# Recommender head: embedding gather, averaged top-layer weights, sigmoid probability per sample

A Trainium2 kernel in raw Bass, and a series of changes to it. Each change is traced through the code, then its result is given.

The kernel averages the top layer over its outputs, so each sample needs only one dot product per table row plus a dense term. Indices at the last row are handled by one precomputed coefficient per table; the others are packed into sortable keys, and the vector engine picks 8 per partition per round with `max` and `match_replace`. In each round the gpsimd engine gathers the picked rows into one of four `got` slots, the tensor engine transposes them and multiplies them by `w_blk`, the scalar engine copies the transposes out of PSUM, and the vector engine masks and sums the result into `acc`. Round 0 is written out and the other rounds run in a loop with `If` guards on the runtime count `n`. Semaphores order the engines, `vec` counts the vector engine's own steps, and the scalar engine applies the final Sigmoid once `acc_ready` is raised.

## The inputs

The reference program's inputs, by name, type and shape:

~~~text
r_dense_features: float32 [2048, 13]
r_sparse_features: int32 [2048, 26]
L0_rec_tables: float32 [26, 12500, 64]
L0_rec_W_bot: float32 [13, 64]
L0_rec_b_bot: float32 [64]
L0_rec_W_top: float32 [1728, 256]
L0_rec_b_top: float32 [256]
~~~

## The kernel

This version passes the check below.

~~~python
from contextlib import ExitStack
import concourse.bass as bass
from concourse import mybir
P = 128
F32 = mybir.dt.float32
I32 = mybir.dt.int32
U32 = mybir.dt.uint32
ALU = mybir.AluOpType
ACT = mybir.ActivationFunctionType
AX = mybir.AxisListType
SLOTS = 8
RING = 4
ROW_BITS = 14
J_BITS = 5
def recommender_head(nc, dense, sparse, tables, w_bot_t, b_bot, w_top, b_top, out):
    T, VOCAB, D = tables.shape
    B, NF = dense.shape
    NTOP = w_top.shape[1]
    J = B // P
    L = J * T
    MAX_ROUNDS = L // SLOTS
    LAST = VOCAB - 1
    PAIRS = SLOTS // 2
    TP = T // 2
    DC = NF + 1
    assert B % P == 0 and D == 64 and T % 2 == 0 and L % SLOTS == 0
    assert VOCAB < 1 << ROW_BITS and J < 1 << J_BITS
    assert T << (ROW_BITS + J_BITS) <= 1 << 24
    assert MAX_ROUNDS % RING == 0
    table_rows = tables.rearrange("t v d -> (t v) d")
    with ExitStack() as ctx:
        def sb(name, shape, dt=F32):
            return ctx.enter_context(nc.sbuf_tensor(name, shape, dt))
        def psum(name, shape):
            return ctx.enter_context(nc.psum_tensor(name, shape, F32))
        def sem(name):
            return ctx.enter_context(nc.semaphore(name))
        idx = sb("idx", [P, L], I32)
        dense_sb = sb("dense_sb", [P, J, NF])
        wt_sb = sb("wt_sb", [P, TP, NTOP])
        wd_sb = sb("wd_sb", [D, NTOP])
        last_rows = sb("last_rows", [T, D])
        wbot_sb = sb("wbot_sb", [D, DC])
        btop_sb = sb("btop_sb", [D, NTOP // D])
        iota_t16k = sb("iota_t16k", [P, J, T])
        iota_j1 = sb("iota_j1", [P, J, T])
        iota_t = sb("iota_t", [P, SLOTS, T])
        iota_j = sb("iota_j", [P, J, SLOTS])
        iota_row = sb("iota_row", [P, P])
        iota_col = sb("iota_col", [P, 1])
        ident = sb("ident", [P, P])
        shift = sb("shift", [P, 2, 2, D])
        ones = sb("ones", [D, P])
        key_base = sb("key_base", [P, L])
        wrap = sb("wrap", [P, L])
        row = sb("row", [P, L])
        key_all = sb("key_all", [P, L])
        keys = sb("keys", [P, L])
        at_last = sb("at_last", [P, L])
        n_last = sb("n_last", [P, 1])
        n_min = sb("n_min", [1, 1])
        n_int = sb("n_int", [1, 1], I32)
        n_rounds = sb("n_rounds", [1, 1], I32)
        top = sb("top", [P, RING, SLOTS])
        code = sb("code", [P, RING, SLOTS], I32)
        tab_row = sb("tab_row", [P, RING, SLOTS], I32)
        tab = sb("tab", [P, RING, SLOTS], I32)
        jj = sb("jj", [P, RING, SLOTS], I32)
        flat = sb("flat", [P, RING, SLOTS], U32)
        got = sb("got", [P, RING, SLOTS, D])
        got_t = sb("got_t", [P, 2, PAIRS, P])
        is_tab = sb("is_tab", [P, SLOTS, T])
        picked = sb("picked", [P, SLOTS, T])
        dots = sb("dots", [P, SLOTS])
        is_j = sb("is_j", [P, J, SLOTS])
        by_j = sb("by_j", [P, J, SLOTS])
        round_sum = sb("round_sum", [P, J])
        acc = sb("acc", [P, J])
        wsum = sb("wsum", [P, TP])
        wdsum = sb("wdsum", [D, 1])
        w_blk = sb("w_blk", [P, 2, T])
        w_dense = sb("w_dense", [D, 1])
        bsum = sb("bsum", [D, 1])
        prods = sb("prods", [D, T + DC])
        coef = sb("coef", [P, T + DC])
        last_part = sb("last_part", [P, J, T])
        dense_part = sb("dense_part", [P, J, NF])
        last_sum = sb("last_sum", [P, J])
        dense_sum = sb("dense_sum", [P, J])
        warm = sb("warm", [1, 1])
        prob = sb("prob", [P, J])
        ps_turn = psum("ps_turn", [P, 2, PAIRS, P])
        ps_dots = psum("ps_dots", [P, 2, 512])
        ps_misc = psum("ps_misc", [P, 4, 512])
        idx_in = sem("idx_in")
        weights_in = sem("weights_in")
        small_in = sem("small_in")
        iotas_ready = sem("iotas_ready")
        vec = sem("vec")
        consts_ready = sem("consts_ready")
        keys_ready = sem("keys_ready")
        count_turned = sem("count_turned")
        count_ready = sem("count_ready")
        wsum_ready = sem("wsum_ready")
        w_moved = sem("w_moved")
        w_ready = sem("w_ready")
        rows_turned = sem("rows_turned")
        prods_ready = sem("prods_ready")
        coef_ready = sem("coef_ready")
        flat_ready = sem("flat_ready")
        gathered = [sem(f"gathered{b}") for b in range(RING)]
        turned = sem("turned")
        copied = sem("copied")
        scored = sem("scored")
        used = sem("used")
        acc_ready = sem("acc_ready")
        prob_ready = sem("prob_ready")
        stored = sem("stored")
        block = ctx.enter_context(nc.Block())
        @block.sync
        def _(sp):
            sp.dma_start(idx[:, :], sparse.rearrange("(p j) t -> p (j t)", p=P)).then_inc(idx_in, 16)
            sp.dma_start(wt_sb[:, :, :], w_top[0:T * D, :].rearrange("(c q) n -> q c n", q=P)).then_inc(weights_in, 16)
            sp.dma_start(wd_sb[:, :], w_top[T * D:T * D + D, :]).then_inc(weights_in, 16)
            sp.wait_ge(prob_ready, 1)
            sp.dma_start(out.rearrange("(p j) -> p j", p=P), prob[:, :]).then_inc(stored, 16)
            sp.wait_ge(stored, 16)
        @block.gpsimd
        def _(pool):
            pool.iota(iota_t16k[:, :, :], [[0, J], [1, T]], base=0,
                      channel_multiplier=0, allow_small_or_imprecise_dtypes=True).then_inc(iotas_ready, 1)
            pool.iota(iota_j1[:, :, :], [[1, J], [0, T]], base=1, channel_multiplier=0,
                      allow_small_or_imprecise_dtypes=True).then_inc(iotas_ready, 1)
            pool.iota(iota_t[:, :, :], [[0, SLOTS], [1, T]], base=0, channel_multiplier=0,
                      allow_small_or_imprecise_dtypes=True).then_inc(iotas_ready, 1)
            pool.iota(iota_j[:, :, :], [[1, J], [0, SLOTS]], base=1, channel_multiplier=0,
                      allow_small_or_imprecise_dtypes=True).then_inc(iotas_ready, 1)
            pool.iota(iota_row[:, :], [[1, P]], base=0, channel_multiplier=0,
                      allow_small_or_imprecise_dtypes=True).then_inc(iotas_ready, 1)
            pool.iota(iota_col[:, :], [[0, 1]], base=0, channel_multiplier=1,
                      allow_small_or_imprecise_dtypes=True).then_inc(iotas_ready, 1)
            due = pool.alloc_register("due")
            pool.reg_mov(due, 1)
            def gather(b):
                pool.wait_ge(flat_ready, due)
                pool.reg_add(due, due, 1)
                for s in range(SLOTS):
                    pool.indirect_dma_start(
                        got[:, b, s, :], None, table_rows,
                        bass.IndirectOffsetOnAxis(ap=flat[:, b, s:s + 1], axis=0),
                    ).then_inc(gathered[b], 16)
            gather(0)
            pool.wait_ge(count_ready, 1)
            n = pool.value_load(n_rounds[0:1, 0:1], min_val=0, max_val=MAX_ROUNDS)
            with pool.Fori(0, MAX_ROUNDS // RING) as i:
                for h in range(1, RING + 1):
                    with pool.If(i * RING + h < n):
                        gather(h % RING)
        @block.scalar
        def _(act):
            act.dma_start(dense_sb[:, :, :], dense.rearrange("(p j) f -> p j f", p=P)).then_inc(small_in, 16)
            act.dma_start(last_rows[:, :], tables[:, LAST, :]).then_inc(small_in, 16)
            act.dma_start(wbot_sb[:, 0:NF], w_bot_t).then_inc(small_in, 16)
            act.dma_start(wbot_sb[:, NF:DC], b_bot.rearrange("(d o) -> d o", o=1)).then_inc(small_in, 16)
            act.dma_start(btop_sb[:, :], b_top.rearrange("(d n) -> d n", d=D)).then_inc(small_in, 16)
            act.wait_ge(consts_ready, 1)
            act.activation(warm[:, :], warm[:, :], ACT.Sigmoid)
            def copy_turned(r, q):
                act.wait_ge(turned, r + 1)
                if not isinstance(r, int):
                    act.wait_ge(scored, r - 1)
                act.activation(got_t[:, q, :, :], ps_turn[:, q, :, :], ACT.Copy).then_inc(copied, 1)
            copy_turned(0, 0)
            act.wait_ge(count_ready, 1)
            n = act.value_load(n_rounds[0:1, 0:1], min_val=0, max_val=MAX_ROUNDS)
            with act.Fori(0, MAX_ROUNDS // RING) as i:
                for h in range(1, RING + 1):
                    with act.If(i * RING + h < n):
                        copy_turned(i * RING + h, h % 2)
            act.wait_ge(acc_ready, 1)
            act.activation(prob[:, :], acc[:, :], ACT.Sigmoid).then_inc(prob_ready, 1)
        @block.tensor
        def _(pe):
            pe.wait_ge(consts_ready, 1)
            pe.wait_ge(keys_ready, 1)
            pe.transpose(ps_misc[0:1, 0, 0:P], n_last[:, :], ident[:, :]).then_inc(count_turned, 1)
            pe.wait_ge(small_in, 16 * 5)
            pe.transpose(ps_misc[0:D, 1, 0:T], last_rows[:, :], ident[0:T, 0:T]).then_inc(rows_turned, 1)
            pe.wait_ge(wsum_ready, 1)
            pe.matmul(ps_misc[:, 2, 0:TP], shift[:, 0, :, :], wsum[:, :], start=True, stop=True)
            pe.matmul(ps_misc[:, 2, TP:2 * TP], shift[:, 1, :, :], wsum[:, :], start=True, stop=True).then_inc(w_moved, 1)
            pe.wait_ge(prods_ready, 1)
            pe.matmul(ps_misc[:, 3, 0:T + DC], ones[:, :], prods[:, :], start=True, stop=True).then_inc(coef_ready, 1)
            def multiply(r, b, q, nth):
                pe.wait_ge(gathered[b], SLOTS * 16 * nth)
                for k in range(PAIRS):
                    mm = pe.transpose(ps_turn[:, q, k, :], got[:, b, 2 * k:2 * k + 2, :], ident[:, :])
                mm.then_inc(turned, 1)
                pe.wait_ge(copied, r + 1)
                if not isinstance(r, int):
                    pe.wait_ge(used, r - 1)
                for k in range(PAIRS):
                    mm = pe.matmul(ps_dots[:, q, 2 * T * k:2 * T * (k + 1)], got_t[:, q, k, :], w_blk[:, :, :],
                                   start=True, stop=True)
                mm.then_inc(scored, 1)
            pe.wait_ge(w_ready, 1)
            multiply(0, 0, 0, 1)
            pe.wait_ge(count_ready, 1)
            n = pe.value_load(n_rounds[0:1, 0:1], min_val=0, max_val=MAX_ROUNDS)
            with pe.Fori(0, MAX_ROUNDS // RING) as i:
                for h in range(1, RING + 1):
                    with pe.If(i * RING + h < n):
                        multiply(i * RING + h, h % RING, h % 2, i + 1 + h // RING)
        @block.vector
        def _(v):
            steps = [0]
            def done():
                return steps[0]
            def count(ins):
                steps[0] += 1
                return ins
            v.memset(ones[:, :], 1.0).then_inc(vec, 1)
            v.memset(w_blk[:, :, :], 0.0).then_inc(vec, 1)
            v.wait_ge(iotas_ready, 6)
            v.tensor_scalar(iota_j1[:, :, :], iota_j1[:, :, :], 1.0 / (1 << J_BITS), None, ALU.mult).then_inc(vec, 1)
            v.tensor_scalar(ident[:, :], iota_row[:, :], iota_col[:, :], None, ALU.is_equal).then_inc(vec, 1)
            v.wait_ge(vec, 4)
            v.scalar_tensor_tensor(out=key_base[:, :], in0=iota_t16k[:, :, :].rearrange("p j t -> p (j t)"), scalar=float(1 << ROW_BITS),
                                   in1=iota_j1[:, :, :].rearrange("p j t -> p (j t)"), op0=ALU.mult, op1=ALU.add).then_inc(vec, 1)
            for o in range(2):
                for m in range(2):
                    ins = v.tensor_copy(shift[:, o, m, :], ident[:, o * D:(o + 1) * D])
                    ins.then_inc(vec, 1)
            v.memset(warm[:, :], 1.0).then_inc(consts_ready, 1)
            v.wait_ge(idx_in, 16)
            v.tensor_scalar(wrap[:, :], idx[:, :], 0.0, float(VOCAB), ALU.is_lt, ALU.mult).then_inc(vec, 1)
            v.wait_ge(vec, 10)
            v.tensor_tensor(row[:, :], wrap[:, :], idx[:, :], ALU.add).then_inc(vec, 1)
            v.wait_ge(vec, 11)
            v.scalar_tensor_tensor(out=key_all[:, :], in0=row[:, :], scalar=0.0, in1=key_base[:, :],
                                   op0=ALU.max, op1=ALU.add).then_inc(vec, 1)
            v.wait_ge(vec, 12)
            v.scalar_tensor_tensor(out=keys[:, :], in0=row[:, :], scalar=float(LAST), in1=key_all[:, :],
                                   op0=ALU.is_lt, op1=ALU.mult).then_inc(vec, 1)
            PRE = 13
            def pick(before, b):
                v.max(top[:, b, :], keys[:, :]).then_inc(vec, 1)
                v.wait_ge(vec, before + 1)
                v.tensor_scalar(code[:, b, :], top[:, b, :], float(1 << J_BITS), None, ALU.mult).then_inc(vec, 1)
                v.match_replace(keys[:, :], top[:, b, :], keys[:, :], 0.0).then_inc(vec, 1)
                v.wait_ge(vec, before + 2)
                v.tensor_scalar(tab_row[:, b, :], code[:, b, :], J_BITS, None, ALU.logical_shift_right).then_inc(vec, 1)
                v.tensor_scalar(tab[:, b, :], code[:, b, :], ROW_BITS + J_BITS, None, ALU.logical_shift_right).then_inc(vec, 1)
                v.tensor_scalar(jj[:, b, :], code[:, b, :], (1 << J_BITS) - 1, None, ALU.bitwise_and).then_inc(vec, 1)
                v.wait_ge(vec, before + 5)
                v.scalar_tensor_tensor(out=flat[:, b, :], in0=tab[:, b, :], scalar=float(VOCAB - (1 << ROW_BITS)),
                                       in1=tab_row[:, b, :], op0=ALU.mult, op1=ALU.add).then_inc(flat_ready, 1)
            NPICK = 6
            def masks(b):
                v.tensor_tensor(is_tab[:, :, :], tab[:, b, :, None].broadcast_to([P, SLOTS, T]), iota_t[:, :, :],
                                ALU.is_equal).then_inc(vec, 1)
                v.tensor_tensor(is_j[:, :, :], jj[:, b, None, :].broadcast_to([P, J, SLOTS]), iota_j[:, :, :],
                                ALU.is_equal).then_inc(vec, 1)
            def add_up(r, before, q):
                v.wait_ge(vec, before)
                v.wait_ge(scored, r + 1)
                v.tensor_tensor(picked[:, :, :], is_tab[:, :, :],
                                ps_dots[:, q, 0:SLOTS * T].rearrange("p (s t) -> p s t", s=SLOTS),
                                ALU.mult).then_inc(used, 1)
                v.wait_ge(used, r + 1)
                v.tensor_reduce(dots[:, :], picked[:, :, :], AX.X, ALU.add).then_inc(vec, 1)
                v.wait_ge(vec, before + 1)
                v.tensor_tensor(by_j[:, :, :], is_j[:, :, :], dots[:, None, :].broadcast_to([P, J, SLOTS]),
                                ALU.mult).then_inc(vec, 1)
                v.wait_ge(vec, before + 2)
                v.tensor_reduce(round_sum[:, :], by_j[:, :, :], AX.X, ALU.add).then_inc(vec, 1)
                v.wait_ge(vec, before + 3)
                v.tensor_tensor(acc[:, :], acc[:, :], round_sum[:, :], ALU.add).then_inc(vec, 1)
            NMASK, NADD = 2, 4
            NROUND = NMASK + NPICK + NADD
            v.wait_ge(vec, PRE)
            pick(PRE, 0)
            base = PRE + NPICK
            v.tensor_scalar(at_last[:, :], row[:, :], float(LAST), 0.0, ALU.is_ge, ALU.add,
                            accum_out=n_last[:, :]).then_inc(keys_ready, 1)
            v.wait_ge(vec, base)
            pick(base, 1)
            base += NPICK
            v.wait_ge(count_turned, 1)
            v.tensor_reduce(n_min[:, :], ps_misc[0:1, 0, 0:P], AX.X, ALU.min).then_inc(vec, 1)
            v.wait_ge(vec, base + 1)
            v.tensor_scalar(n_int[:, :], n_min[:, :], -1.0, float(L + SLOTS - 1), ALU.mult, ALU.add).then_inc(vec, 1)
            v.wait_ge(vec, base + 2)
            v.tensor_scalar(n_rounds[:, :], n_int[:, :], SLOTS.bit_length() - 1, None,
                            ALU.logical_shift_right).then_inc(count_ready, 1)
            base += 2
            v.wait_ge(weights_in, 32)
            v.tensor_reduce(wsum[:, :], wt_sb[:, :, :], AX.X, ALU.add).then_inc(wsum_ready, 1)
            v.tensor_reduce(wdsum[:, :], wd_sb[:, :], AX.X, ALU.add).then_inc(vec, 1)
            v.wait_ge(small_in, 16 * 5)
            v.tensor_reduce(bsum[:, :], btop_sb[:, :], AX.X, ALU.add).then_inc(vec, 1)
            v.wait_ge(vec, base + 1)
            v.tensor_scalar(w_dense[:, :], wdsum[:, :], 1.0 / NTOP, None, ALU.mult).then_inc(vec, 1)
            v.wait_ge(w_moved, 1)
            moved = ps_misc[:, 2, 0:T].rearrange("p (o c) -> p c o", o=2)
            v.tensor_scalar(w_blk[0:D, 0, :].rearrange("p (c o) -> p c o", o=2), moved[0:D, :, :], 1.0 / NTOP, None, ALU.mult).then_inc(vec, 1)
            v.tensor_scalar(w_blk[D:P, 1, :].rearrange("p (c o) -> p c o", o=2), moved[D:P, :, :], 1.0 / NTOP, None, ALU.mult).then_inc(w_ready, 1)
            v.wait_ge(rows_turned, 1)
            v.wait_ge(vec, base + 4)
            v.tensor_tensor(prods[:, 0:T], w_blk[0:D, 0, :], ps_misc[0:D, 1, 0:T], ALU.mult).then_inc(vec, 1)
            v.tensor_scalar(prods[:, T:T + DC], wbot_sb[:, :], w_dense[:, :], None, ALU.mult).then_inc(vec, 1)
            v.wait_ge(vec, base + 6)
            v.scalar_tensor_tensor(out=prods[:, T + NF:T + DC], in0=bsum[:, :], scalar=1.0 / NTOP, in1=prods[:, T + NF:T + DC],
                                   op0=ALU.mult, op1=ALU.add).then_inc(prods_ready, 1)
            v.wait_ge(coef_ready, 1)
            v.tensor_copy(coef[:, :], ps_misc[:, 3, 0:T + DC]).then_inc(vec, 1)
            v.wait_ge(vec, base + 7)
            v.tensor_tensor(last_part[:, :, :], at_last[:, :].rearrange("p (j t) -> p j t", j=J),
                            coef[:, None, 0:T].broadcast_to([P, J, T]), ALU.mult).then_inc(vec, 1)
            v.tensor_tensor(dense_part[:, :, :], dense_sb[:, :, :],
                            coef[:, None, T:T + NF].broadcast_to([P, J, NF]), ALU.mult).then_inc(vec, 1)
            v.wait_ge(vec, base + 9)
            v.tensor_reduce(last_sum[:, :], last_part[:, :, :], AX.X, ALU.add).then_inc(vec, 1)
            v.tensor_reduce(dense_sum[:, :], dense_part[:, :, :], AX.X, ALU.add).then_inc(vec, 1)
            v.wait_ge(vec, base + 11)
            v.scalar_tensor_tensor(out=acc[:, :], in0=dense_sum[:, :], scalar=coef[:, T + NF:T + DC], in1=last_sum[:, :],
                                   op0=ALU.add, op1=ALU.add).then_inc(vec, 1)
            base += 12
            v.wait_ge(vec, base)
            masks(0)
            pick(base + NMASK, 2)
            add_up(0, base + NMASK + NPICK, 0)
            v.wait_ge(vec, base + NROUND)
            v.wait_ge(count_ready, 1)
            n = v.value_load(n_rounds[0:1, 0:1], min_val=0, max_val=MAX_ROUNDS)
            round_end = v.alloc_register("round_end")
            v.reg_mov(round_end, base + 2 * NROUND)
            with v.Fori(0, MAX_ROUNDS // RING) as i:
                for h in range(1, RING + 1):
                    r = i * RING + h
                    with v.If(r < n):
                        before = r * NROUND + base
                        masks(h % RING)
                        pick(before + NMASK, (h + 2) % RING)
                        add_up(r, before + NMASK + NPICK, h % 2)
                        v.wait_ge(vec, round_end)
                        v.reg_add(round_end, round_end, NROUND)
            v.nop().then_inc(acc_ready, 1)
def kernel(**inputs):
    import numpy as _np
    import concourse.bacc as _bacc
    from concourse import mybir as _mybir
    from concourse.bass_utils import run_bass_kernel_spmd as _run
    nc = _bacc.Bacc("TRN2", target_bir_lowering=False, num_devices=1)
    given = {
        "dense": inputs["r_dense_features"],
        "sparse": inputs["r_sparse_features"],
        "tables": inputs["L0_rec_tables"],
        "w_bot_t": _np.ascontiguousarray(_np.asarray(inputs["L0_rec_W_bot"]).T),
        "b_bot": inputs["L0_rec_b_bot"],
        "w_top": inputs["L0_rec_W_top"],
        "b_top": inputs["L0_rec_b_top"],
    }
    arrays, args = {}, []
    for name, a in given.items():
        a = _np.ascontiguousarray(a)
        arrays[f"in_{name}"] = a
        args.append(nc.dram_tensor(f"in_{name}", a.shape, _mybir.dt.from_np(a.dtype), kind="ExternalInput").ap())
    batch = arrays["in_dense"].shape[0]
    args.append(nc.dram_tensor("out_prob", (batch,), _mybir.dt.float32, kind="ExternalOutput").ap())
    recommender_head(nc, *args)
    r = _run(nc, [arrays], core_ids=[0])
    return r.results[0]["out_prob"]
~~~

## The check

Each version is built for the chip and then run in the instruction-level simulator with its race detector on. The run must end, and the outputs must be finite and agree with the reference within bounds. A version can fail by a data race (a PSUM bank conflict among them), a semaphore race, a deadlock, NaN or inf, wrong values, a read of memory that it has not written, or a refusal by the build. The simulator fills memory that was never written with NaN and refuses most reads of bytes that still belong to an earlier tile.

## Change 1, to the kernel above

~~~diff
--- before.py
+++ after.py
@@ -139,23 +139,21 @@
                       allow_small_or_imprecise_dtypes=True).then_inc(iotas_ready, 1)
             pool.iota(iota_col[:, :], [[0, 1]], base=0, channel_multiplier=1,
                       allow_small_or_imprecise_dtypes=True).then_inc(iotas_ready, 1)
-            due = pool.alloc_register("due")
-            pool.reg_mov(due, 1)
-            def gather(b):
-                pool.wait_ge(flat_ready, due)
-                pool.reg_add(due, due, 1)
+            def gather(r, b, nth):
+                pool.wait_ge(iotas_ready, 6)
+                pool.wait_ge(flat_ready, r + 1)
                 for s in range(SLOTS):
                     pool.indirect_dma_start(
                         got[:, b, s, :], None, table_rows,
                         bass.IndirectOffsetOnAxis(ap=flat[:, b, s:s + 1], axis=0),
                     ).then_inc(gathered[b], 16)
-            gather(0)
+            gather(0, 0, 0)
             pool.wait_ge(count_ready, 1)
             n = pool.value_load(n_rounds[0:1, 0:1], min_val=0, max_val=MAX_ROUNDS)
             with pool.Fori(0, MAX_ROUNDS // RING) as i:
                 for h in range(1, RING + 1):
                     with pool.If(i * RING + h < n):
-                        gather(h % RING)
+                        gather(i * RING + h, h % RING, None)
         @block.scalar
         def _(act):
             act.dma_start(dense_sb[:, :, :], dense.rearrange("(p j) f -> p j f", p=P)).then_inc(small_in, 16)
@@ -330,21 +328,17 @@
             masks(0)
             pick(base + NMASK, 2)
             add_up(0, base + NMASK + NPICK, 0)
-            v.wait_ge(vec, base + NROUND)
             v.wait_ge(count_ready, 1)
             n = v.value_load(n_rounds[0:1, 0:1], min_val=0, max_val=MAX_ROUNDS)
-            round_end = v.alloc_register("round_end")
-            v.reg_mov(round_end, base + 2 * NROUND)
             with v.Fori(0, MAX_ROUNDS // RING) as i:
                 for h in range(1, RING + 1):
                     r = i * RING + h
                     with v.If(r < n):
                         before = r * NROUND + base
+                        v.wait_ge(vec, before)
                         masks(h % RING)
                         pick(before + NMASK, (h + 2) % RING)
                         add_up(r, before + NMASK + NPICK, h % 2)
-                        v.wait_ge(vec, round_end)
-                        v.reg_add(round_end, round_end, NROUND)
             v.nop().then_inc(acc_ready, 1)
 def kernel(**inputs):
     import numpy as _np
~~~

The change makes `gather` wait on `flat_ready` at `r + 1` instead of a register, adds an `iotas_ready` wait there, and moves the vector engine's `vec` wait from the end of each round to its start. Two things are to be checked: whether `flat_ready` at `r + 1` means that round's `flat` slot is written, and whether the last write of `acc` has landed before `acc_ready` is raised.

Each `pick` raises `flat_ready` once, on its `flat` write. The three calls ahead of the loop fill slots 0, 1 and 2, and looped round r fills slot `(h + 2) % RING`, so increment r + 1 belongs to slot r % 4. `gather(i * RING + h, h % RING, None)` waits for r + 1 and reads that slot, so the wait names the right write. The wait on `iotas_ready` at 6 is met by the six iotas issued above it.

On `vec`, `base` is 39 and `NROUND` is 12. The addition into `acc` closes round r as increment 51 + 12r, and the wait in front of it, `v.wait_ge(vec, before + 3)` in `add_up`, asks for 50 + 12r. The new `v.wait_ge(vec, before)` covers an addition only when another round is entered. After the last round, `v.nop().then_inc(acc_ready, 1)` follows directly. The Trainium skill's PSUM page says a nop waits for earlier instructions to be dispatched, not completed. `acc_ready` can rise with the addition in flight, and the final Sigmoid reads `acc` unordered with that write.

Verdict: it fails with a data race.

Result: the version failed with a data race.

~~~text
RaceCondition: Single-core race (core 0)
READ(acc) without proper synchronization with prior op WRITE(acc) which is DVE instruction #285, but this READ is only synchronized with DVE instructions through #284.
Prior Instruction I-772 : DVE TensorTensor wait:S[vec]>=R[DVE_tmp_769] out=[dt.float32@acc_set:[[16, 128], [1, 16]]] in=[dt.float32@acc_set:[[16, 128], [1, 16]], dt.float32@round_sum_set:[[16, 128], [1, 16]]] op=AluOpType.add  update:S[vec]++1
Current Instruction I-322 : ACT Activation wait:S[acc_ready]>=1 out=[dt.float32@prob_set:[[16, 128], [1, 16]]] in=[dt.float32@acc_set:[[16, 128], [1, 16]], 0, 1, 0] func=ActivationFunctionType.Sigmoid  update:S[prob_ready]++1
~~~

## Change 2, to the kernel above

~~~diff
--- before.py
+++ after.py
@@ -333,8 +333,6 @@
             v.wait_ge(vec, base + NROUND)
             v.wait_ge(count_ready, 1)
             n = v.value_load(n_rounds[0:1, 0:1], min_val=0, max_val=MAX_ROUNDS)
-            round_end = v.alloc_register("round_end")
-            v.reg_mov(round_end, base + 2 * NROUND)
             with v.Fori(0, MAX_ROUNDS // RING) as i:
                 for h in range(1, RING + 1):
                     r = i * RING + h
@@ -343,8 +341,7 @@
                         masks(h % RING)
                         pick(before + NMASK, (h + 2) % RING)
                         add_up(r, before + NMASK + NPICK, h % 2)
-                        v.wait_ge(vec, round_end)
-                        v.reg_add(round_end, round_end, NROUND)
+                        v.wait_ge(vec, before + NROUND)
             v.nop().then_inc(acc_ready, 1)
 def kernel(**inputs):
     import numpy as _np
~~~

The change drops the `round_end` register and makes each looped round end with a wait on `vec` at `before + NROUND`, computed from the loop index. Two things are to be checked: whether `before + NROUND` equals the count that `vec` reaches when round `r` has finished, and whether the last addition into `acc` has landed before `acc_ready` is raised.

`base` is 13 + 6 + 6 + 2 + 12 = 39 when the rounds begin. A round raises `vec` 2 times in `masks`, 6 times in `pick` and 4 times in `add_up`; its `flat` write raises `flat_ready` and its `picked` write raises `used` instead. Round 0 therefore ends at 51 and round r at 39 + 12(r + 1). `before` is `r * NROUND + base`, so `before + NROUND` gives 63 for r = 1 and 75 for r = 2, which are the same numbers.

The twelfth increment of a round is attached to `v.tensor_tensor(acc[:, :], acc[:, :], round_sum[:, :], ALU.add)`. Only vector instructions raise `vec`, and exactly `before + NROUND` increments have been issued when the wait is reached, so it passes only with the addition's own increment. `v.nop().then_inc(acc_ready, 1)` stands behind that wait after the last looped round. If n is 1 or less, `v.wait_ge(vec, base + NROUND)` at 51 covers round 0 in the same way. The scalar engine's `act.wait_ge(acc_ready, 1)` is thus met only by a finished `acc`.

Verdict: it passes the check.

Result: the version passed the check.

## Change 3, on top of change 2

~~~diff
--- before.py
+++ after.py
@@ -139,23 +139,20 @@
                       allow_small_or_imprecise_dtypes=True).then_inc(iotas_ready, 1)
             pool.iota(iota_col[:, :], [[0, 1]], base=0, channel_multiplier=1,
                       allow_small_or_imprecise_dtypes=True).then_inc(iotas_ready, 1)
-            due = pool.alloc_register("due")
-            pool.reg_mov(due, 1)
-            def gather(b):
-                pool.wait_ge(flat_ready, due)
-                pool.reg_add(due, due, 1)
+            def gather(r, b, nth):
+                pool.wait_ge(flat_ready, r + 1)
                 for s in range(SLOTS):
                     pool.indirect_dma_start(
                         got[:, b, s, :], None, table_rows,
                         bass.IndirectOffsetOnAxis(ap=flat[:, b, s:s + 1], axis=0),
                     ).then_inc(gathered[b], 16)
-            gather(0)
+            gather(0, 0, 0)
             pool.wait_ge(count_ready, 1)
             n = pool.value_load(n_rounds[0:1, 0:1], min_val=0, max_val=MAX_ROUNDS)
             with pool.Fori(0, MAX_ROUNDS // RING) as i:
                 for h in range(1, RING + 1):
                     with pool.If(i * RING + h < n):
-                        gather(h % RING)
+                        gather(i * RING + h, h % RING, None)
         @block.scalar
         def _(act):
             act.dma_start(dense_sb[:, :, :], dense.rearrange("(p j) f -> p j f", p=P)).then_inc(small_in, 16)
@@ -330,14 +327,13 @@
             masks(0)
             pick(base + NMASK, 2)
             add_up(0, base + NMASK + NPICK, 0)
-            v.wait_ge(vec, base + NROUND)
-            v.wait_ge(count_ready, 1)
             n = v.value_load(n_rounds[0:1, 0:1], min_val=0, max_val=MAX_ROUNDS)
             with v.Fori(0, MAX_ROUNDS // RING) as i:
                 for h in range(1, RING + 1):
                     r = i * RING + h
                     with v.If(r < n):
                         before = r * NROUND + base
+                        v.wait_ge(vec, before)
                         masks(h % RING)
                         pick(before + NMASK, (h + 2) % RING)
                         add_up(r, before + NMASK + NPICK, h % 2)
~~~

The change has `gather` wait on `flat_ready` at `r + 1`, removes the vector engine's `vec` and `count_ready` waits before its `value_load`, and adds a `vec` wait at the start of each looped round. Two things are to be checked: whether `n_rounds` is written before the vector engine's `value_load` reads it, and whether every addition into `acc` has landed before `acc_ready` is raised.

`n_rounds` is written by a vector `tensor_scalar` that raises `count_ready`, which the vector engine no longer waits for. Later comes the write of `w_blk[D:P, 1, :]`. By the Trainium skill's PSUM page, the vector engine's queue is strict FIFO and an increment attached to an engine instruction fires on its completion, so this write's increment covers the earlier Vector instructions too, the `n_rounds` write included. That write raises `w_ready`; the tensor engine waits for that before `multiply(0, 0, 0, 1)` raises `scored`, and `add_up(0, base + NMASK + NPICK, 0)` waits for `scored` at 1 ahead of `value_load`. The value is there.

Round 0's addition into `acc` is `vec` increment 51, and round 1 opens with `v.wait_ge(vec, before)` at 51. Each looped round closes with a wait at 39 + 12(r + 1), whose last increment is the addition's own, so the `nop` follows a finished `acc`. Increment 51 would go uncovered only if all 128 partitions held at most 8 indices below `LAST`, leaving n at 1 or less. Any batch that enters the loop is ordered.

Verdict: it passes the check.

Result: the version passed the check.

## Change 4, on top of change 3

~~~diff
--- before.py
+++ after.py
@@ -337,7 +337,6 @@
                         masks(h % RING)
                         pick(before + NMASK, (h + 2) % RING)
                         add_up(r, before + NMASK + NPICK, h % 2)
-                        v.wait_ge(vec, before + NROUND)
             v.nop().then_inc(acc_ready, 1)
 def kernel(**inputs):
     import numpy as _np
~~~

The change removes the wait on `vec` at `before + NROUND` from the end of each looped round, leaving the wait at `before` at the start of the round. Two things are to be checked: whether the wait at `before` covers everything the previous round wrote that the next one uses, and whether the last round's addition into `acc` has landed before `acc_ready` is raised.

`before` is 39 + 12r, the number of `vec` increments issued ahead of round r, so `v.wait_ge(vec, before)` includes the previous round's addition into `acc`. Two writes are not on `vec`. `picked` is covered by `v.wait_ge(used, r + 1)` in `add_up`. `flat` is read only by `gather`, behind `flat_ready`; round r refills the slot of round r - 2, whose gathers the tensor engine awaited through `gathered` before raising the `scored` count that `add_up` waited for. What the next round uses is covered.

That start wait sits inside `with v.If(r < n)`, so it covers a round only when another follows. For the last round, r = n - 1, the addition into `acc` is increment 39 + 12n. The last wait executed is `v.wait_ge(vec, before + 3)` in `add_up`, at 38 + 12n, which reaches `round_sum` and stops there. `v.nop().then_inc(acc_ready, 1)` comes next with no wait on the addition. The scalar engine's last wait is for `acc_ready` at 1, so its Sigmoid reads `acc` while the last addition may still be writing it.

Verdict: it fails with a data race.

Result: the version failed with a data race.

~~~text
RaceCondition: Single-core race (core 0)
READ(acc) without proper synchronization with prior op WRITE(acc) which is DVE instruction #285, but this READ is only synchronized with DVE instructions through #284.
Prior Instruction I-766 : DVE TensorTensor wait:S[vec]>=R[DVE_tmp_763] out=[dt.float32@acc_set:[[16, 128], [1, 16]]] in=[dt.float32@acc_set:[[16, 128], [1, 16]], dt.float32@round_sum_set:[[16, 128], [1, 16]]] op=AluOpType.add  update:S[vec]++1
Current Instruction I-317 : ACT Activation wait:S[acc_ready]>=1 out=[dt.float32@prob_set:[[16, 128], [1, 16]]] in=[dt.float32@acc_set:[[16, 128], [1, 16]], 0, 1, 0] func=ActivationFunctionType.Sigmoid  update:S[prob_ready]++1
~~~
